# A change to a kernel

A Trainium2 kernel in Tile for eight cores. Each change is traced through the code before it is run; then its result is given, and at the end why.

## The inputs

From the reference program:

~~~python
kernel_name = 'mk_seq_preln_d1_jaxref_r4_71f852'
_drawn_inputs = setup_float32
def setup_float32(seed: int=0):
    np.random.seed(seed)
    _w = jnp.asarray
    def _L0_attn_setup():
        import jax, jax.numpy as jnp
        import numpy as np
        D_MODEL = 256
        N_HEADS = 16
        D_K = D_MODEL // N_HEADS
        SEQ = 1024
        BATCH = 2
        LOCAL_WINDOW = 128
        SCALE = 1.0 / float(np.sqrt(D_K))
        INIT = 1.0 / float(np.sqrt(D_MODEL))
        def _local_mask(seq_len: int) -> jnp.ndarray:
            i = jnp.arange(seq_len)[:, None]
            j = jnp.arange(seq_len)[None, :]
            return (j <= i) & (j >= i - LOCAL_WINDOW)
        key = jax.random.key(0)
        ks = jax.random.split(key, 9)
        mk = lambda k: jax.random.normal(k, (D_MODEL, D_MODEL), dtype=jnp.float32) * INIT
        return {'x': jax.random.normal(ks[0], (BATCH, SEQ, D_MODEL), dtype=jnp.float32), 'Wq': mk(ks[1]), 'bq': jnp.zeros((D_MODEL,), jnp.float32), 'Wk': mk(ks[2]), 'bk': jnp.zeros((D_MODEL,), jnp.float32), 'Wv': mk(ks[3]), 'bv': jnp.zeros((D_MODEL,), jnp.float32), 'Wo': mk(ks[4]), 'bo': jnp.zeros((D_MODEL,), jnp.float32)}
    _L0_attn_in = _L0_attn_setup()
    def _L0_ffn_setup():
        import jax, jax.numpy as jnp
        import numpy as np
        key = jax.random.key(0)
        kx, kw = jax.random.split(key)
        x = jax.random.normal(kx, (32, 1024, 256), dtype=jnp.float32)
        weight = jax.random.normal(kw, (256, 256), dtype=jnp.float32) * 0.01
        return {'x': x, 'weight': weight}
    _L0_ffn_in = _L0_ffn_setup()
    _d = {'L0_attn_x': _L0_attn_in['x'], 'L0_attn_Wq': _L0_attn_in['Wq'], 'L0_attn_bq': _L0_attn_in['bq'], 'L0_attn_Wk': _L0_attn_in['Wk'], 'L0_attn_bk': _L0_attn_in['bk'], 'L0_attn_Wv': _L0_attn_in['Wv'], 'L0_attn_bv': _L0_attn_in['bv'], 'L0_attn_Wo': _L0_attn_in['Wo'], 'L0_attn_bo': _L0_attn_in['bo'], 'L0_ffn_weight': _L0_ffn_in['weight']}
    _x0 = _d['L0_attn_x']
    _d['L0_attn_x'] = jax.random.normal(jax.random.fold_in(jax.random.key(0), 1), (8, 1024, 256), dtype=_x0.dtype)
    del _x0
    return _d
def setup_float32(seed=0):
    import zlib
    import numpy as np
    out = dict(_drawn_inputs(seed))
    spreads = {'L0_attn_bq': (0.0, 0.539),
     'L0_attn_bk': (0.0, 0.8),
     'L0_attn_bv': (0.0, 0.1),
     'L0_attn_bo': (0.0, 0.1)}
    factors = {}
    for name, (base, spread) in spreads.items():
        noise = np.random.default_rng([zlib.crc32(name.encode()), seed]).standard_normal(out[name].shape)
        drawn = base * np.exp(spread * noise) if base else spread * noise
        out[name] = jnp.asarray(drawn.astype(out[name].dtype))
    for name, factor in factors.items():
        out[name] = (out[name] * factor).astype(out[name].dtype)
    return out
def setup_inputs():
    return {k: jnp.asarray(v).astype(jnp.bfloat16) for k, v in setup_float32(0).items()}
~~~

## The kernel

This version passes the check below.

~~~python
import contextlib
from concourse import mybir, bass
import concourse.tile as tile
from concourse.libnrt import (
    TRN2_NUM_CORES_PER_NODE,
    PhysicalAddress,
    get_dma_mask_from_physical,
    logical_to_physical_core_id,
)
from concourse.kernels.custom_comms.operand import DstId, remote_transfer
F32 = mybir.dt.float32
BF16 = mybir.dt.bfloat16
ALU = mybir.AluOpType
ACTF = mybir.ActivationFunctionType
AX = mybir.AxisListType
PS = bass.MemoryType.PSUM
S = 1024
D = 256
H = 16
NT = 8
EPS_LN = 1e-5
EPS_ATT = 1e-9
SCALE = 0.25
CHUNKS = [(0, 2), (2, 2), (4, 2), (6, 1), (7, 1)]
LAG = 2
NWARM = 24
def input_shard_spec():
    return {"L0_attn_x": (("core_a", "core_b", "hbm"), None, None)}
def kernel(tc, ins, outs):
    nc = tc.nc
    x = ins["L0_attn_x"]
    out = outs[0]
    pid = nc.sync.partition_id()
    with (
        tc.sbuf_pool(name="const", bufs=1) as cp,
        tc.sbuf_pool(name="work", bufs=2) as wp,
        tc.tile_pool(name="ps_s", bufs=2, space=PS) as ps_s,
        tc.tile_pool(name="ps_c", bufs=2, space=PS) as ps_c,
        tc.tile_pool(name="ps_m", bufs=2, space=PS) as ps_m,
    ):
        x_sb = cp.tile([128, NT, D], BF16, name="x_sb")
        xr = x[0].rearrange("(t p) d -> p t d", p=128)
        wsrc = {"q": "L0_attn_Wq", "k": "L0_attn_Wk", "v": "L0_attn_Wv", "o": "L0_attn_Wo", "f": "L0_ffn_weight"}
        w_sb = {n: cp.tile([128, 2, D], BF16, name=f"w{n}_sb") for n in wsrc}
        def loadw(eng, n):
            eng.dma_start(out=w_sb[n][:], in_=ins[wsrc[n]].rearrange("(c p) i -> p c i", p=128))
        b6 = cp.tile([6, 128], BF16, name="b6")
        bo = cp.tile([2, D], BF16, name="bo")
        for g in range(2):
            nc.sync.dma_start(out=x_sb[:, 2 * g:2 * g + 2], in_=xr[:, 2 * g:2 * g + 2])
        loadw(nc.scalar, "q")
        loadw(nc.scalar, "k")
        for i, n in enumerate("qkv"):
            nc.sync.dma_start(out=b6[2 * i:2 * i + 2, :], in_=ins[f"L0_attn_b{n}"].rearrange("(c p) -> c p", p=128))
        nc.sync.dma_start(out=x_sb[:, 4:8], in_=xr[:, 4:8])
        loadw(nc.sync, "v")
        loadw(nc.sync, "o")
        nc.sync.dma_start(out=bo[:], in_=ins["L0_attn_bo"].rearrange("(o d) -> o d", o=1).broadcast_to([2, D]))
        loadw(nc.sync, "f")
        prs = [cp.tile([128, 2, 2, 256], BF16, name=f"pr{i}") for i in range(4)]
        prl = [cp.tile([128, 2, 2, 2, 128], BF16, name=f"prl{i}") for i in range(2)]
        junk = cp.tile([128, 256], BF16, name="junk")
        nc.vector.memset(junk[:], 0.0)
        warm = cp.tile([1, 2], F32, name="warm")
        nc.vector.memset(warm[:], 0.0)
        nc.scalar.activation(out=warm[:], in_=warm[:], func=ACTF.Exp)
        ident = cp.tile([128, 128], BF16, name="ident")
        nc.gpsimd.memset(ident[:], 1.0)
        nc.gpsimd.affine_select(out=ident[:], in_=ident[:], pattern=[[-1, 128]], compare_op=ALU.is_equal,
                                fill=0.0, base=0, channel_multiplier=1)
        mhalf = cp.tile([128, NT], F32, name="mhalf")
        nc.vector.memset(mhalf[:], -0.5)
        hm = cp.tile([128, 2], F32, name="hm")
        nc.vector.memset(hm[:, 0:1], 0.0)
        for r in range(4):
            nc.vector.memset(hm[32 * r:32 * r + 16, 0:1], 1.0)
        nc.vector.tensor_scalar(out=hm[:, 1:2], in0=hm[:, 0:1], scalar1=-1.0, scalar2=1.0, op0=ALU.mult, op1=ALU.add)
        ones_r = cp.tile([2, 128], BF16, name="ones_r")
        nsel = cp.tile([2, 1], F32, name="nsel")
        nc.vector.memset(nsel[:], -1.0)
        nc.vector.memset(nsel[0:1, :], 0.0)
        nc.vector.memset(ones_r[:], 1.0)
        ones_c = cp.tile([128, 1], BF16, name="ones_c")
        nc.vector.memset(ones_c[:], 1.0)
        xn = cp.tile([128, NT, D], BF16, name="xn")
        xnT = cp.tile([128, 2, S], BF16, name="xnT")
        st = cp.tile([128, NT, 6], F32, name="st1")
        mv = cp.tile([128, NT, 2], F32, name="mv1")
        rs = cp.tile([128, NT], F32, name="rs1")
        def ln_stats(src, t0, n, st, mv, rs):
            for t in range(t0, t0 + n):
                nc.vector.bn_stats(out=st[:, t], in_=src(t))
                nc.vector.bn_aggr(out=mv[:, t], in_=st[:, t])
            ve = wp.tile([128, n], F32, name="lntmp", tag="lntmp")
            nc.vector.tensor_scalar(out=ve[:], in0=mv[:, t0:t0 + n, 1], scalar1=EPS_LN, scalar2=None, op0=ALU.add)
            nc.gpsimd.tensor_tensor(out=rs[:, t0:t0 + n], in0=ve[:], in1=mhalf[:, 0:n], op=ALU.pow)
        def ln_norm(src, dst, t, mv, rs):
            nc.vector.tensor_scalar(out=dst(t), in0=src(t), scalar1=mv[:, t, 0:1], scalar2=rs[:, t:t + 1],
                                    op0=ALU.subtract, op1=ALU.mult)
        xs_ = lambda t: x_sb[:, t]
        xn_ = lambda t: xn[:, t]
        def ln1(g):
            ln_stats(xs_, 2 * g, 2, st, mv, rs)
            for t in (2 * g, 2 * g + 1):
                ln_norm(xs_, xn_, t, mv, rs)
        def ln1_T(g):
            p = ps_m.tile([128, 2, D], BF16, name="pmb", tag="pm")
            for t in (2 * g, 2 * g + 1):
                for ic in range(2):
                    nc.tensor.transpose(p[:, ic, (t - 2 * g) * 128:(t - 2 * g + 1) * 128],
                                        xn[:, t, ic * 128:(ic + 1) * 128], ident[:])
            nc.scalar.copy(out=xnT[:, :, g * 256:(g + 1) * 256], in_=p[:])
        wT = {}
        w_src = dict(w_sb)
        def make_wT(n):
            t = cp.tile([128, 2, D], BF16, name=f"w{n}T")
            p = ps_m.tile([128, 2, D], BF16, name="pmb", tag="pm")
            for ic in range(2):
                for oc in range(2):
                    nc.tensor.transpose(p[:, ic, oc * 128:(oc + 1) * 128],
                                        w_src[n][:, oc, ic * 128:(ic + 1) * 128], ident[:])
            nc.scalar.copy(out=t[:], in_=p[:])
            wT[n] = t
        qT = cp.tile([128, 2, S], BF16, name="qT")
        kTz = cp.tile([128, 2, 16, 2, 64], BF16, name="kTz")
        vbd = cp.tile([128, 16, 8, 34], BF16, name="vbd")
        bcol = cp.tile([128, 6], F32, name="bcol")
        bcolb = cp.tile([128, 6], BF16, name="bcolb")
        bkm = cp.tile([128, 2], F32, name="bkm")
        def proj_qk(hb, oc):
            cs = slice(hb * 512, hb * 512 + 512)
            ks = slice(hb * 8, hb * 8 + 8)
            if True:
                p = ps_m.tile([128, 512], F32, name="pm", tag="pm")
                for ic in range(2):
                    nc.tensor.matmul(p[:], wT["q"][:, ic, oc * 128:(oc + 1) * 128], xnT[:, ic, cs],
                                     start=ic == 0, stop=ic == 1)
                nc.scalar.activation(out=qT[:, oc, cs], in_=p[:], func=ACTF.Identity, bias=bcol[:, oc:oc + 1], scale=1.0)
                p = ps_m.tile([128, 512], F32, name="pm", tag="pm")
                for ic in range(2):
                    nc.tensor.matmul(p[:], wT["k"][:, ic, oc * 128:(oc + 1) * 128], xnT[:, ic, cs],
                                     start=ic == 0, stop=ic == 1)
                pv = p[:].rearrange("p (k c) -> p k c", c=64)
                nc.scalar.activation(out=kTz[:, oc, ks, 0, :], in_=pv, func=ACTF.Identity,
                                     bias=bkm[:, oc:oc + 1], scale=hm[:, 0:1])
                nc.vector.tensor_scalar(out=kTz[:, oc, ks, 1, :], in0=pv, scalar1=bcol[:, 2 + oc:3 + oc],
                                        scalar2=hm[:, 1:2], op0=ALU.add, op1=ALU.mult)
        def proj_v(g):
            p = ps_m.tile([128, 4, 128], F32, name="pm", tag="pm")
            for kk in range(4):
                kap = 4 * g + kk
                for s in range(2):
                    for ic in range(2):
                        rhs = wT["v"][:, ic].rearrange("p (a s d) -> p a s d", s=2, d=16)[:, :, s, :]
                        nc.tensor.matmul(p[64 * s:64 * s + 64, kk].rearrange("p (a d) -> p a d", d=16),
                                         xnT[:, ic, kap * 64:kap * 64 + 64], rhs, start=ic == 0, stop=ic == 1,
                                         skip_group_check=True)
            pv = p[:].rearrange("p k (a d) -> p k a d", d=16)
            nc.scalar.copy(out=vbd[0:64, 4 * g:4 * g + 4, :, 0:16], in_=pv[0:64])
            nc.vector.tensor_copy(vbd[64:128, 4 * g:4 * g + 4, :, 17:33], pv[64:128])
        stack = contextlib.ExitStack()
        stack.enter_context(tc.manual_schedule(engines={mybir.EngineType.PE, mybir.EngineType.DVE,
                                                        mybir.EngineType.Activation, mybir.EngineType.Pool}))
        hot = ps_s.tile([128, 2, 512], F32, name="sc", tag="sc")
        for i in range(NWARM):
            nc.tensor.matmul(hot[:, i % 2, 0:256], junk[:, 0:128], junk[:], start=True, stop=True)
        tri = cp.tile([128, 2, 128], BF16, name="tri")
        msk = cp.tile([128, 2, 64], BF16, name="msk")
        for i, pr in enumerate(prs):
            z = 192 if i % 2 == 0 else 0
            nc.gpsimd.memset(pr[:, :, :, z:z + 64], 0.0)
        ln_stats(xs_, 0, 2, st, mv, rs)
        ln_stats(xs_, 2, 2, st, mv, rs)
        nc.gpsimd.memset(vbd[:, 0:8], 0.0)
        make_wT("q")
        make_wT("k")
        pt = ps_m.tile([128, 512], BF16, name="pmb", tag="pm")
        nc.tensor.transpose(pt[:, 0:6], b6[:], ident[0:6, 0:6])
        nc.vector.tensor_copy(bcol[:], pt[:, 0:6])
        nc.vector.tensor_copy(bcolb[:], pt[:, 0:6])
        nc.vector.tensor_scalar(out=bkm[:], in0=bcol[:, 2:4], scalar1=hm[:, 0:1], scalar2=None, op0=ALU.mult)
        for t in range(4):
            ln_norm(xs_, xn_, t, mv, rs)
        ln1_T(0)
        ln1_T(1)
        nc.gpsimd.memset(tri[:], 1.0)
        nc.gpsimd.affine_select(out=tri[:, 0], in_=tri[:, 0], pattern=[[1, 128]], compare_op=ALU.is_ge,
                                fill=0.0, base=0, channel_multiplier=-1)
        nc.gpsimd.affine_select(out=tri[:, 1], in_=tri[:, 1], pattern=[[-1, 128]], compare_op=ALU.is_ge,
                                fill=0.0, base=0, channel_multiplier=1)
        nc.gpsimd.memset(vbd[0:64, 0:8, :, 16:17], 1.0)
        nc.gpsimd.memset(vbd[64:128, 0:8, :, 33:34], 1.0)
        ln_stats(xs_, 4, 2, st, mv, rs)
        ln_stats(xs_, 6, 2, st, mv, rs)
        for s in range(2):
            nc.vector.tensor_copy(msk[64 * s:64 * s + 64], tri[64 * s:64 * s + 64, :, 64 * s:64 * s + 64])
        nc.gpsimd.memset(vbd[:, 8:16], 0.0)
        nc.gpsimd.memset(vbd[0:64, 8:16, :, 16:17], 1.0)
        nc.gpsimd.memset(vbd[64:128, 8:16, :, 33:34], 1.0)
        for pr in prl:
            nc.gpsimd.memset(pr[:, :, 1, :, 0:64], 0.0)
        for oc in range(2):
            proj_qk(0, oc)
        pcs = {}
        started = set()
        rden = cp.tile([128, NT, H], F32, name="rden")
        def get_pc(j):
            if j not in pcs:
                pcs[j] = ps_c.tile([128, 512], F32, name="pc", tag="pc")
            return pcs[j]
        NG = 4 * (NT - 1) + 2
        def group(g):
            return (g // 4, g % 4 // 2, g % 2) if g < 4 * (NT - 1) else (NT - 1, g - 4 * (NT - 1), None)
        def scores(g, sc):
            t, rp, b = group(g)
            if b is not None:
                us = [(o, 2 * t + b, 192 * o, 192) for o in range(2)]
            else:
                us = [(o, 2 * t, 128 * o, 128) for o in range(2)] + [(o, 2 * t + 1, 256 + 64 * o, 64) for o in range(2)]
            for (o, kap, off, w) in us:
                for i in range(2):
                    r = 2 * rp + i
                    nc.tensor.matmul(sc[:, i, off:off + w],
                                     kTz[32 * r:32 * r + 32, o, kap].rearrange("p s c -> p (s c)"),
                                     qT[32 * r:32 * r + 32, o, 64 * kap:64 * kap + w], start=True, stop=True)
        def mask(eng, ap, which, n):
            eng.tensor_tensor(out=ap, in0=ap, in1=msk[:, which].unsqueeze(1).broadcast_to([128, n, 64]), op=ALU.mult)
        def exp_mask(g, sc):
            t, rp, b = group(g)
            if b is not None:
                pr = prs[g % len(prs)]
                z = 64 * b
                nc.scalar.activation(out=pr[:, :, :, z:z + 192], in_=sc[:, :, 0:384].rearrange("p i (o c) -> p i o c", o=2),
                                     func=ACTF.Exp, scale=SCALE)
                v4 = pr[:].rearrange("p i o c -> p (i o) c")
                mask(nc.vector, v4[:, :, z:z + 64], 0, 4)
                mask(nc.gpsimd, v4[:, :, z + 128:z + 192], 1, 4)
            else:
                pr = prl[rp]
                nc.scalar.activation(out=pr[:, :, 0], in_=sc[:, :, 0:256].rearrange("p i (o c) -> p i o c", o=2),
                                     func=ACTF.Exp, scale=SCALE)
                nc.scalar.activation(out=pr[:, :, 1, :, 64:128],
                                     in_=sc[:, :, 256:384].rearrange("p i (o c) -> p i o c", o=2),
                                     func=ACTF.Exp, scale=SCALE)
                for kp in range(2):
                    for i in range(2):
                        mask(nc.vector, pr[:, i, kp, :, 64 * kp:64 * kp + 64], 0, 2)
        def pv(g):
            t, rp, b = group(g)
            def mm(j, lhsT, kap, p):
                nc.tensor.matmul(get_pc(j)[:, 34 * p:34 * p + 34], lhsT, vbd[:, kap, p],
                                 start=j not in started, stop=True, skip_group_check=True)
                started.add(j)
            if b is not None:
                pr = prs[g % len(prs)]
                for d in range(2):
                    for i in range(2):
                        for o in range(2):
                            mm(t + d, pr[:, i, o, 128 * d:128 * d + 128], 2 * t + b, 4 * o + 2 * rp + i)
            else:
                for kp in range(2):
                    for i in range(2):
                        for o in range(2):
                            mm(t, prl[rp][:, i, kp, o], 2 * t + kp, 4 * o + 2 * rp + i)
        def keep_warm(j):
            nc.tensor.matmul(get_pc(j)[:, 272:512], junk[:, 0:128], junk[:, 0:240], start=False, stop=True,
                             skip_group_check=True)
        y = cp.tile([128, NT, D], F32, name="y")
        zn = cp.tile([128, NT, D], BF16, name="zn")
        st2 = cp.tile([128, NT, 6], F32, name="st2")
        mv2 = cp.tile([128, NT, 2], F32, name="mv2")
        rs2 = cp.tile([128, NT], F32, name="rs2")
        obs = [cp.tile([128, n, D], BF16, name=f"ob{c}") for c, (j0, n) in enumerate(CHUNKS)]
        evs = [cp.tile([128, 8, n, D], BF16, name=f"every{c}") for c, (j0, n) in enumerate(CHUNKS)]
        chunk_of = {j0 + i: (c, i) for c, (j0, n) in enumerate(CHUNKS) for i in range(n)}
        cns = {}
        brow2 = cp.tile([2, D], BF16, name="brow2")
        def tail_a1(j):
            pc = pcs[j][:, 0:272].rearrange("p (h e) -> p h e", e=17)
            nc.vector.reciprocal(out=rden[:, j], in_=pc[:, :, 16])
            cn = wp.tile([128, H, 16], BF16, name="cn", tag="cn")
            nc.vector.tensor_tensor(out=cn[:], in0=pc[:, :, 0:16],
                                    in1=rden[:, j].unsqueeze(2).broadcast_to([128, H, 16]), op=ALU.mult)
            cns[j] = cn
        def tail_a2(j):
            cn = cns[j]
            p = ps_m.tile([128, 2, 128], BF16, name="pmb", tag="pm")
            cnf = cn[:].rearrange("p h d -> p (h d)")
            for ic in range(2):
                nc.tensor.transpose(p[:, ic], cnf[:, ic * 128:(ic + 1) * 128], ident[:])
            cT = wp.tile([128, 2, 128], BF16, name="cT", tag="cT")
            nc.vector.tensor_copy(cT[:], p[:])
            cns[j] = cT
        def tail_b(j):
            cT = cns[j]
            p = ps_m.tile([128, 256], F32, name="pm", tag="pm")
            nc.tensor.matmul(p[:], ones_r[:], brow2[:], start=True, stop=False)
            for ic in range(2):
                nc.tensor.matmul(p[:], cT[:, ic], wT["o"][:, ic], start=False, stop=ic == 1)
            nc.vector.tensor_tensor(out=y[:, j], in0=p[:], in1=x_sb[:, j], op=ALU.add)
            ln_stats(lambda t: y[:, t], j, 1, st2, mv2, rs2)
        def tail_c1(j):
            ln_norm(lambda t: y[:, t], lambda t: zn[:, t], j, mv2, rs2)
        def tail_c2(j):
            p = ps_m.tile([128, 2, 128], BF16, name="pmb", tag="pm")
            for ic in range(2):
                nc.tensor.transpose(p[:, ic], zn[:, j, ic * 128:(ic + 1) * 128], ident[:])
            zT = wp.tile([128, 2, 128], BF16, name="zT", tag="zT")
            nc.vector.tensor_copy(zT[:], p[:])
            cns[j] = zT
        def tail_d(j):
            zT = cns.pop(j)
            p = ps_m.tile([128, 256], F32, name="pm", tag="pm")
            for ic in range(2):
                nc.tensor.matmul(p[:], zT[:, ic], wT["f"][:, ic], start=ic == 0, stop=ic == 1)
            c, i = chunk_of[j]
            nc.vector.tensor_tensor(out=obs[c][:, i], in0=p[:], in1=y[:, j], op=ALU.add)
        def signs():
            a = cp.tile([128, 2, D], BF16, name="wf_s")
            b = cp.tile([128, 2, D], BF16, name="wf_n")
            nc.vector.tensor_scalar(out=a[:], in0=w_sb["f"][:], scalar1=0.0, scalar2=None, op0=ALU.is_gt)
            nc.vector.tensor_scalar(out=b[:], in0=w_sb["f"][:], scalar1=0.0, scalar2=None, op0=ALU.is_lt)
            nc.vector.tensor_tensor(out=a[:], in0=a[:], in1=b[:], op=ALU.subtract)
            w_src["f"] = a
        sx = cp.tile([128, 2], BF16, name="sx")
        sv = cp.tile([128, 2], BF16, name="sv")
        svf = cp.tile([128, 2], F32, name="svf")
        brow = cp.tile([2, D], F32, name="brow")
        brow_h = cp.tile([2, D], BF16, name="brow_h")
        def bias_1():
            p = ps_m.tile([128, 512], F32, name="pm", tag="pm")
            for ic in range(2):
                for t in range(NT):
                    nc.tensor.matmul(p[:, ic:ic + 1], xn[:, t, ic * 128:(ic + 1) * 128], ones_c[:],
                                     start=t == 0, stop=t == NT - 1)
            nc.vector.tensor_copy(sx[:], p[:, 0:2])
        def bias_2():
            p = ps_m.tile([128, 512], F32, name="pm", tag="pm")
            for oc in range(2):
                for ic in range(2):
                    nc.tensor.matmul(p[:, oc:oc + 1], wT["v"][:, ic, oc * 128:(oc + 1) * 128], sx[:, ic:ic + 1],
                                     start=ic == 0, stop=ic == 1)
            nc.vector.scalar_tensor_tensor(out=svf[:], in0=bcol[:, 4:6], scalar=float(S), in1=p[:, 0:2],
                                           op0=ALU.mult, op1=ALU.add)
            nc.vector.tensor_scalar(out=sv[:], in0=svf[:], scalar1=EPS_ATT, scalar2=None, op0=ALU.mult)
        def bias_3():
            p = ps_m.tile([128, 512], F32, name="pm", tag="pm")
            for i, (col, c) in enumerate([(bcolb, 4), (bcolb, 5), (sv, 0), (sv, 1)]):
                nc.tensor.matmul(p[0:2, 0:D], col[:, c:c + 1].broadcast_to([128, 2]), wT["o"][:, c % 2, :],
                                 start=i == 0, stop=i == 3)
            nc.vector.tensor_tensor(out=brow[:], in0=p[0:2, 0:D], in1=bo[:], op=ALU.add)
            nc.vector.tensor_copy(brow_h[:], brow[:])
            nc.vector.scalar_tensor_tensor(out=brow2[:], in0=brow_h[:], scalar=nsel[:], in1=brow[:],
                                           op0=ALU.mult, op1=ALU.add)
        extra = {i: [] for i in range(80)}
        def norm_T(g):
            for t in (2 * g, 2 * g + 1):
                ln_norm(xs_, xn_, t, mv, rs)
            ln1_T(g)
        extra[0] += [lambda: make_wT("v"), lambda: proj_v(0)]
        extra[1] += [lambda: norm_T(2)]
        extra[2] += [lambda: norm_T(3)]
        extra[3] += [lambda: proj_qk(1, 0)]
        extra[4] += [lambda: proj_qk(1, 1)]
        extra[5] += [bias_1, lambda: make_wT("o")]
        extra[6] += [lambda: proj_v(1)]
        extra[7] += [bias_2, signs, lambda: make_wT("f")]
        extra[9] += [bias_3]
        extra[11] += [lambda: proj_v(2)]
        extra[13] += [lambda: proj_v(3)]
        with tc.collective(replica_groups=[list(range(8))], shared_outs=[e[:] for e in evs], sems=len(CHUNKS)) as tcc:
            def send(c):
                j0, n = CHUNKS[c]
                if c == 0:
                    tcc.wait_entry_barrier(synchronizes=[evs[0][:]])
                for arm in tc.SwitchCoreId([mybir.EngineType.Pool], n=2 * TRN2_NUM_CORES_PER_NODE):
                    rank = arm.logical % 8
                    base = arm.logical - rank
                    phys = [logical_to_physical_core_id(base + r, arm.node_id_4 & 1, trn_type="TRN2")
                            for r in range(8)]
                    if rank:
                        pa = PhysicalAddress.from_phys(phys[0])
                        tcc.remote_dma_fused([remote_transfer(
                            dst_ids=[DstId(rid=pa.rid, pnc=pa.pnc)],
                            dma_engine_mask=get_dma_mask_from_physical(phys[rank], phys[0]),
                            remote_sem=tcc.sems[c].sem,
                            src=obs[c][:], dst=evs[c][:, rank])])
                    else:
                        total = sum(bin(get_dma_mask_from_physical(phys[r], phys[0])).count("1") for r in range(1, 8))
                        tcc.wait_inc(tcc.sems[c], total, acquire=[evs[c][:]])
                with tc.If(pid == 0):
                    nc.sync.dma_start(out=out[0].rearrange("(t p) d -> p t d", p=128)[:, j0:j0 + n], in_=obs[c][:])
                    for i in range(n):
                        nc.sync.dma_start(out=out.rearrange("r (t p) d -> p r t d", p=128)[:, 1:8, j0 + i],
                                          in_=evs[c][:, 1:8, i])
            done_g = {}
            for j in range(NT):
                done_g[j] = (4 * j + 3 if j < NT - 1 else NG - 1) + LAG
            tails = {}
            steps = ((tail_a1, 0), (tail_a2, 2), (tail_b, 6), (tail_c1, 7), (tail_c2, 9), (tail_d, 11))
            for j in range(NT):
                for f, off in steps:
                    slot = done_g[j] + off
                    tails.setdefault(slot, []).append((f, j))
                c, i = chunk_of[j]
                if i == CHUNKS[c][1] - 1:
                    tails[slot].append((lambda j: send(chunk_of[j][0]), j))
            for g in range(NG + LAG + 16):
                if g < NG:
                    sc = ps_s.tile([128, 2, 512], F32, name="sc", tag="sc")
                    scores(g, sc)
                if 0 <= g - LAG < NG:
                    pv(g - LAG)
                    if started and g < NG - 2:
                        keep_warm(max(started))
                for f, j in tails.get(g, []):
                    f(j)
                if g < NG:
                    exp_mask(g, sc)
                for f in extra[g]:
                    f()
        stack.close()
~~~

## The check

Each version is built for the chip and then run in the instruction-level simulator with its race detector on. The run must end, and the outputs must be finite and agree with the reference within bounds. A version can fail by a data race, a semaphore race, a deadlock, NaN or inf, wrong values, a read of memory that it has not written, or a refusal by the build. The simulator fills memory that was never written with NaN and refuses most reads of bytes that still belong to an earlier tile. Tile gives a tile its slot at its first write; tiles of one tag take their slots in the order in which the code first writes them, while other ready work may be reordered; a deadlock over slots is found when the kernel is built.

## Change 1, to the kernel above

~~~diff
--- before.py
+++ after.py
@@ -44,17 +44,20 @@
         w_sb = {n: cp.tile([128, 2, D], BF16, name=f"w{n}_sb") for n in wsrc}
         def loadw(eng, n):
             eng.dma_start(out=w_sb[n][:], in_=ins[wsrc[n]].rearrange("(c p) i -> p c i", p=128))
-        b6 = cp.tile([6, 128], BF16, name="b6")
+        brows = {n: cp.tile([1, D], BF16, name=f"b{n}row") for n in "qkv"}
         bo = cp.tile([2, D], BF16, name="bo")
-        for g in range(2):
-            nc.sync.dma_start(out=x_sb[:, 2 * g:2 * g + 2], in_=xr[:, 2 * g:2 * g + 2])
+        def loadb(n):
+            nc.sync.dma_start(out=brows[n][:], in_=ins[f"L0_attn_b{n}"].rearrange("(o d) -> o d", o=1))
+        nc.sync.dma_start(out=x_sb[:, 0:2], in_=xr[:, 0:2])
         loadw(nc.scalar, "q")
         loadw(nc.scalar, "k")
-        for i, n in enumerate("qkv"):
-            nc.sync.dma_start(out=b6[2 * i:2 * i + 2, :], in_=ins[f"L0_attn_b{n}"].rearrange("(c p) -> c p", p=128))
+        nc.sync.dma_start(out=x_sb[:, 2:4], in_=xr[:, 2:4])
+        loadb("q")
+        loadb("k")
+        loadw(nc.sync, "v")
         nc.sync.dma_start(out=x_sb[:, 4:8], in_=xr[:, 4:8])
-        loadw(nc.sync, "v")
         loadw(nc.sync, "o")
+        loadb("v")
         nc.sync.dma_start(out=bo[:], in_=ins["L0_attn_bo"].rearrange("(o d) -> o d", o=1).broadcast_to([2, D]))
         loadw(nc.sync, "f")
         prs = [cp.tile([128, 2, 2, 256], BF16, name=f"pr{i}") for i in range(4)]
@@ -75,11 +78,11 @@
         for r in range(4):
             nc.vector.memset(hm[32 * r:32 * r + 16, 0:1], 1.0)
         nc.vector.tensor_scalar(out=hm[:, 1:2], in0=hm[:, 0:1], scalar1=-1.0, scalar2=1.0, op0=ALU.mult, op1=ALU.add)
-        ones_r = cp.tile([2, 128], BF16, name="ones_r")
+        ones_r = cp.tile([2, 256], BF16, name="ones_r")
+        nc.vector.memset(ones_r[:], 1.0)
         nsel = cp.tile([2, 1], F32, name="nsel")
         nc.vector.memset(nsel[:], -1.0)
         nc.vector.memset(nsel[0:1, :], 0.0)
-        nc.vector.memset(ones_r[:], 1.0)
         ones_c = cp.tile([128, 1], BF16, name="ones_c")
         nc.vector.memset(ones_c[:], 1.0)
         xn = cp.tile([128, NT, D], BF16, name="xn")
@@ -99,17 +102,6 @@
                                     op0=ALU.subtract, op1=ALU.mult)
         xs_ = lambda t: x_sb[:, t]
         xn_ = lambda t: xn[:, t]
-        def ln1(g):
-            ln_stats(xs_, 2 * g, 2, st, mv, rs)
-            for t in (2 * g, 2 * g + 1):
-                ln_norm(xs_, xn_, t, mv, rs)
-        def ln1_T(g):
-            p = ps_m.tile([128, 2, D], BF16, name="pmb", tag="pm")
-            for t in (2 * g, 2 * g + 1):
-                for ic in range(2):
-                    nc.tensor.transpose(p[:, ic, (t - 2 * g) * 128:(t - 2 * g + 1) * 128],
-                                        xn[:, t, ic * 128:(ic + 1) * 128], ident[:])
-            nc.scalar.copy(out=xnT[:, :, g * 256:(g + 1) * 256], in_=p[:])
         wT = {}
         w_src = dict(w_sb)
         def make_wT(n):
@@ -122,42 +114,55 @@
             nc.scalar.copy(out=t[:], in_=p[:])
             wT[n] = t
         qT = cp.tile([128, 2, S], BF16, name="qT")
-        kTz = cp.tile([128, 2, 16, 2, 64], BF16, name="kTz")
+        kraw = cp.tile([128, 4, 2, 256], BF16, name="kraw")
+        kTz = cp.tile([128, 2, 2, S], BF16, name="kTz")
         vbd = cp.tile([128, 16, 8, 34], BF16, name="vbd")
-        bcol = cp.tile([128, 6], F32, name="bcol")
-        bcolb = cp.tile([128, 6], BF16, name="bcolb")
-        bkm = cp.tile([128, 2], F32, name="bkm")
-        def proj_qk(hb, oc):
-            cs = slice(hb * 512, hb * 512 + 512)
-            ks = slice(hb * 8, hb * 8 + 8)
-            if True:
-                p = ps_m.tile([128, 512], F32, name="pm", tag="pm")
+        bcolb = cp.tile([128, 2], BF16, name="bcolb")
+        def ph_stats(p):
+            ln_stats(xs_, 2 * p, 2, st, mv, rs)
+        def ph_norm(p):
+            for t in (2 * p, 2 * p + 1):
+                ln_norm(xs_, xn_, t, mv, rs)
+        def ph_T(p):
+            ps = ps_m.tile([128, 2, D], BF16, name="pmb", tag="pm")
+            for t in (2 * p, 2 * p + 1):
                 for ic in range(2):
-                    nc.tensor.matmul(p[:], wT["q"][:, ic, oc * 128:(oc + 1) * 128], xnT[:, ic, cs],
-                                     start=ic == 0, stop=ic == 1)
-                nc.scalar.activation(out=qT[:, oc, cs], in_=p[:], func=ACTF.Identity, bias=bcol[:, oc:oc + 1], scale=1.0)
-                p = ps_m.tile([128, 512], F32, name="pm", tag="pm")
+                    nc.tensor.transpose(ps[:, ic, (t - 2 * p) * 128:(t - 2 * p + 1) * 128],
+                                        xn[:, t, ic * 128:(ic + 1) * 128], ident[:])
+            nc.scalar.copy(out=xnT[:, :, p * 256:(p + 1) * 256], in_=ps[:])
+        def proj(n, p):
+            ps = ps_m.tile([128, 2, 256], F32, name="pm", tag="pm")
+            for oc in range(2):
                 for ic in range(2):
-                    nc.tensor.matmul(p[:], wT["k"][:, ic, oc * 128:(oc + 1) * 128], xnT[:, ic, cs],
-                                     start=ic == 0, stop=ic == 1)
-                pv = p[:].rearrange("p (k c) -> p k c", c=64)
-                nc.scalar.activation(out=kTz[:, oc, ks, 0, :], in_=pv, func=ACTF.Identity,
-                                     bias=bkm[:, oc:oc + 1], scale=hm[:, 0:1])
-                nc.vector.tensor_scalar(out=kTz[:, oc, ks, 1, :], in0=pv, scalar1=bcol[:, 2 + oc:3 + oc],
-                                        scalar2=hm[:, 1:2], op0=ALU.add, op1=ALU.mult)
-        def proj_v(g):
-            p = ps_m.tile([128, 4, 128], F32, name="pm", tag="pm")
+                    nc.tensor.matmul(ps[:, oc], wT[n][:, ic, oc * 128:(oc + 1) * 128],
+                                     xnT[:, ic, p * 256:(p + 1) * 256], start=ic == 0, stop=False)
+                nc.tensor.matmul(ps[:, oc], brows[n][:, oc * 128:(oc + 1) * 128], ones_r[0:1, :],
+                                 start=False, stop=True)
+            return ps
+        def ph_q(p):
+            nc.scalar.copy(out=qT[:, :, p * 256:(p + 1) * 256], in_=proj("q", p)[:])
+        def ph_k(p):
+            nc.scalar.copy(out=kraw[:, p], in_=proj("k", p)[:])
+            for s in range(2):
+                nc.vector.tensor_scalar(out=kTz[:, s, :, p * 256:(p + 1) * 256], in0=kraw[:, p],
+                                        scalar1=hm[:, s:s + 1], scalar2=None, op0=ALU.mult)
+        def ph_v(p):
+            ps = ps_m.tile([128, 4, 128], F32, name="pm", tag="pm")
             for kk in range(4):
-                kap = 4 * g + kk
-                for s in range(2):
-                    for ic in range(2):
+                kap = 4 * p + kk
+                for ic in range(2):
+                    for s in range(2):
                         rhs = wT["v"][:, ic].rearrange("p (a s d) -> p a s d", s=2, d=16)[:, :, s, :]
-                        nc.tensor.matmul(p[64 * s:64 * s + 64, kk].rearrange("p (a d) -> p a d", d=16),
+                        nc.tensor.matmul(ps[64 * s:64 * s + 64, kk].rearrange("p (a d) -> p a d", d=16),
                                          xnT[:, ic, kap * 64:kap * 64 + 64], rhs, start=ic == 0, stop=ic == 1,
                                          skip_group_check=True)
-            pv = p[:].rearrange("p k (a d) -> p k a d", d=16)
-            nc.scalar.copy(out=vbd[0:64, 4 * g:4 * g + 4, :, 0:16], in_=pv[0:64])
-            nc.vector.tensor_copy(vbd[64:128, 4 * g:4 * g + 4, :, 17:33], pv[64:128])
+            pv_ = ps[:].rearrange("p k (a d) -> p k a d", d=16)
+            for s in range(2):
+                dst = vbd[64 * s:64 * s + 64, 4 * p:4 * p + 4, :, 17 * s:17 * s + 16]
+                if p % 2 == 0:
+                    nc.scalar.copy(out=dst, in_=pv_[64 * s:64 * s + 64])
+                else:
+                    nc.vector.tensor_copy(dst, pv_[64 * s:64 * s + 64])
         stack = contextlib.ExitStack()
         stack.enter_context(tc.manual_schedule(engines={mybir.EngineType.PE, mybir.EngineType.DVE,
                                                         mybir.EngineType.Activation, mybir.EngineType.Pool}))
@@ -166,41 +171,37 @@
             nc.tensor.matmul(hot[:, i % 2, 0:256], junk[:, 0:128], junk[:], start=True, stop=True)
         tri = cp.tile([128, 2, 128], BF16, name="tri")
         msk = cp.tile([128, 2, 64], BF16, name="msk")
-        for i, pr in enumerate(prs):
-            z = 192 if i % 2 == 0 else 0
-            nc.gpsimd.memset(pr[:, :, :, z:z + 64], 0.0)
-        ln_stats(xs_, 0, 2, st, mv, rs)
-        ln_stats(xs_, 2, 2, st, mv, rs)
-        nc.gpsimd.memset(vbd[:, 0:8], 0.0)
         make_wT("q")
         make_wT("k")
-        pt = ps_m.tile([128, 512], BF16, name="pmb", tag="pm")
-        nc.tensor.transpose(pt[:, 0:6], b6[:], ident[0:6, 0:6])
-        nc.vector.tensor_copy(bcol[:], pt[:, 0:6])
-        nc.vector.tensor_copy(bcolb[:], pt[:, 0:6])
-        nc.vector.tensor_scalar(out=bkm[:], in0=bcol[:, 2:4], scalar1=hm[:, 0:1], scalar2=None, op0=ALU.mult)
-        for t in range(4):
-            ln_norm(xs_, xn_, t, mv, rs)
-        ln1_T(0)
-        ln1_T(1)
+        def fill(n):
+            for i in range(n):
+                nc.tensor.matmul(hot[:, i % 2, 0:256], junk[:, 0:128], junk[:], start=True, stop=True)
+        ph_stats(0)
         nc.gpsimd.memset(tri[:], 1.0)
         nc.gpsimd.affine_select(out=tri[:, 0], in_=tri[:, 0], pattern=[[1, 128]], compare_op=ALU.is_ge,
                                 fill=0.0, base=0, channel_multiplier=-1)
         nc.gpsimd.affine_select(out=tri[:, 1], in_=tri[:, 1], pattern=[[-1, 128]], compare_op=ALU.is_ge,
                                 fill=0.0, base=0, channel_multiplier=1)
-        nc.gpsimd.memset(vbd[0:64, 0:8, :, 16:17], 1.0)
-        nc.gpsimd.memset(vbd[64:128, 0:8, :, 33:34], 1.0)
-        ln_stats(xs_, 4, 2, st, mv, rs)
-        ln_stats(xs_, 6, 2, st, mv, rs)
+        for i, pr in enumerate(prs):
+            z = 192 if i % 2 == 0 else 0
+            nc.gpsimd.memset(pr[:, :, :, z:z + 64], 0.0)
+        def vbd_blank(p):
+            ks = slice(4 * p, 4 * p + 4)
+            nc.gpsimd.memset(vbd[:, ks], 0.0)
+            nc.gpsimd.memset(vbd[0:64, ks, :, 16:17], 1.0)
+            nc.gpsimd.memset(vbd[64:128, ks, :, 33:34], 1.0)
+        fill(6)
+        ph_norm(0)
+        ph_stats(1)
+        vbd_blank(0)
+        ph_T(0)
+        fill(4)
+        ph_q(0)
+        ph_k(0)
         for s in range(2):
             nc.vector.tensor_copy(msk[64 * s:64 * s + 64], tri[64 * s:64 * s + 64, :, 64 * s:64 * s + 64])
-        nc.gpsimd.memset(vbd[:, 8:16], 0.0)
-        nc.gpsimd.memset(vbd[0:64, 8:16, :, 16:17], 1.0)
-        nc.gpsimd.memset(vbd[64:128, 8:16, :, 33:34], 1.0)
-        for pr in prl:
-            nc.gpsimd.memset(pr[:, :, 1, :, 0:64], 0.0)
-        for oc in range(2):
-            proj_qk(0, oc)
+        ph_norm(1)
+        ph_T(1)
         pcs = {}
         started = set()
         rden = cp.tile([128, NT, H], F32, name="rden")
@@ -221,7 +222,7 @@
                 for i in range(2):
                     r = 2 * rp + i
                     nc.tensor.matmul(sc[:, i, off:off + w],
-                                     kTz[32 * r:32 * r + 32, o, kap].rearrange("p s c -> p (s c)"),
+                                     kTz[32 * r:32 * r + 32, :, o, 64 * kap:64 * kap + 64],
                                      qT[32 * r:32 * r + 32, o, 64 * kap:64 * kap + w], start=True, stop=True)
         def mask(eng, ap, which, n):
             eng.tensor_tensor(out=ap, in0=ap, in1=msk[:, which].unsqueeze(1).broadcast_to([128, n, 64]), op=ALU.mult)
@@ -288,13 +289,13 @@
             cnf = cn[:].rearrange("p h d -> p (h d)")
             for ic in range(2):
                 nc.tensor.transpose(p[:, ic], cnf[:, ic * 128:(ic + 1) * 128], ident[:])
-            cT = wp.tile([128, 2, 128], BF16, name="cT", tag="cT")
+            cT = wp.tile([128, 2, 128], BF16, name="cT", tag="cT", bufs=3)
             nc.vector.tensor_copy(cT[:], p[:])
             cns[j] = cT
         def tail_b(j):
             cT = cns[j]
             p = ps_m.tile([128, 256], F32, name="pm", tag="pm")
-            nc.tensor.matmul(p[:], ones_r[:], brow2[:], start=True, stop=False)
+            nc.tensor.matmul(p[:], ones_r[:, 0:128], brow2[:], start=True, stop=False)
             for ic in range(2):
                 nc.tensor.matmul(p[:], cT[:, ic], wT["o"][:, ic], start=False, stop=ic == 1)
             nc.vector.tensor_tensor(out=y[:, j], in0=p[:], in1=x_sb[:, j], op=ALU.add)
@@ -340,34 +341,44 @@
                 for ic in range(2):
                     nc.tensor.matmul(p[:, oc:oc + 1], wT["v"][:, ic, oc * 128:(oc + 1) * 128], sx[:, ic:ic + 1],
                                      start=ic == 0, stop=ic == 1)
-            nc.vector.scalar_tensor_tensor(out=svf[:], in0=bcol[:, 4:6], scalar=float(S), in1=p[:, 0:2],
+                nc.tensor.matmul(p[:, 2 + oc:3 + oc], brows["v"][:, oc * 128:(oc + 1) * 128], ones_r[0:1, 0:1],
+                                 start=True, stop=True)
+            nc.vector.tensor_copy(bcolb[:], p[:, 2:4])
+            nc.vector.scalar_tensor_tensor(out=svf[:], in0=bcolb[:], scalar=float(S), in1=p[:, 0:2],
                                            op0=ALU.mult, op1=ALU.add)
             nc.vector.tensor_scalar(out=sv[:], in0=svf[:], scalar1=EPS_ATT, scalar2=None, op0=ALU.mult)
         def bias_3():
             p = ps_m.tile([128, 512], F32, name="pm", tag="pm")
-            for i, (col, c) in enumerate([(bcolb, 4), (bcolb, 5), (sv, 0), (sv, 1)]):
-                nc.tensor.matmul(p[0:2, 0:D], col[:, c:c + 1].broadcast_to([128, 2]), wT["o"][:, c % 2, :],
+            for i, (col, c) in enumerate([(bcolb, 0), (bcolb, 1), (sv, 0), (sv, 1)]):
+                nc.tensor.matmul(p[0:2, 0:D], col[:, c:c + 1].broadcast_to([128, 2]), wT["o"][:, c, :],
                                  start=i == 0, stop=i == 3)
             nc.vector.tensor_tensor(out=brow[:], in0=p[0:2, 0:D], in1=bo[:], op=ALU.add)
             nc.vector.tensor_copy(brow_h[:], brow[:])
             nc.vector.scalar_tensor_tensor(out=brow2[:], in0=brow_h[:], scalar=nsel[:], in1=brow[:],
                                            op0=ALU.mult, op1=ALU.add)
         extra = {i: [] for i in range(80)}
-        def norm_T(g):
-            for t in (2 * g, 2 * g + 1):
-                ln_norm(xs_, xn_, t, mv, rs)
-            ln1_T(g)
-        extra[0] += [lambda: make_wT("v"), lambda: proj_v(0)]
-        extra[1] += [lambda: norm_T(2)]
-        extra[2] += [lambda: norm_T(3)]
-        extra[3] += [lambda: proj_qk(1, 0)]
-        extra[4] += [lambda: proj_qk(1, 1)]
-        extra[5] += [bias_1, lambda: make_wT("o")]
-        extra[6] += [lambda: proj_v(1)]
-        extra[7] += [bias_2, signs, lambda: make_wT("f")]
-        extra[9] += [bias_3]
-        extra[11] += [lambda: proj_v(2)]
-        extra[13] += [lambda: proj_v(3)]
+        def prl_blank():
+            for pr in prl:
+                nc.gpsimd.memset(pr[:, :, 1, :, 0:64], 0.0)
+        for slot, fs in {
+            0: [lambda: make_wT("v")],
+            1: [lambda: ph_v(0), lambda: ph_q(1)],
+            2: [lambda: ph_k(1), lambda: vbd_blank(1)],
+            3: [lambda: ph_stats(2)],
+            4: [lambda: ph_norm(2), lambda: ph_stats(3)],
+            5: [lambda: ph_T(2)],
+            6: [lambda: ph_q(2), lambda: ph_norm(3)],
+            7: [lambda: ph_v(1), lambda: vbd_blank(2)],
+            8: [lambda: ph_k(2)],
+            9: [lambda: ph_T(3), lambda: make_wT("o")],
+            10: [bias_1, lambda: ph_q(3), lambda: vbd_blank(3)],
+            11: [lambda: ph_k(3)],
+            12: [bias_2, signs, prl_blank],
+            13: [lambda: ph_v(2), lambda: make_wT("f")],
+            14: [bias_3],
+            16: [lambda: ph_v(3)],
+        }.items():
+            extra[slot] += fs
         with tc.collective(replica_groups=[list(range(8))], shared_outs=[e[:] for e in evs], sems=len(CHUNKS)) as tcc:
             def send(c):
                 j0, n = CHUNKS[c]
@@ -400,7 +411,7 @@
             steps = ((tail_a1, 0), (tail_a2, 2), (tail_b, 6), (tail_c1, 7), (tail_c2, 9), (tail_d, 11))
             for j in range(NT):
                 for f, off in steps:
-                    slot = done_g[j] + off
+                    slot = done_g[j] + off + (4 if j == 0 and off > 2 else 0)
                     tails.setdefault(slot, []).append((f, j))
                 c, i = chunk_of[j]
                 if i == CHUNKS[c][1] - 1:
@@ -413,6 +424,7 @@
                     pv(g - LAG)
                     if started and g < NG - 2:
                         keep_warm(max(started))
+                        keep_warm(max(started))
                 for f, j in tails.get(g, []):
                     f(j)
                 if g < NG:
~~~

### Trace

1. The diff, in order.
 - Loads: `b6` becomes three `[1, 256]` rows `brows`; the sync loads are reordered.
 - `ones_r` grows to `[2, 256]`, and its memset moves up.
 - `ln1`, `ln1_T`, `proj_qk`, `proj_v`, `bcol` and `bkm` go. `ph_*`, `proj` and `kraw` arrive. `kTz` becomes `[128, 2(s), 2(oc), 1024]`, and `bcolb` becomes `[128, 2]`.
 - The prologue is reordered, with `fill` writing `hot`, and `vbd_blank` per four key blocks.
 - `scores` takes a three-dimensional `lhsT`.
 - Tag `cT` gets `bufs=3`; `tail_b` slices `ones_r`.
 - `bias_2` makes the v-bias columns by matmul; `bias_3` reindexes.
 - A new `extra` table; j=0 tails with `off > 2` move by 4; `keep_warm` runs twice.

2. Names. Is a removed name still read? `bcol` was read in `proj_qk`, `bias_2` and the prologue, all replaced. `bias_3` now indexes `bcolb` with c = 0, 1, within its two columns. `b6`, `norm_T` and `ln1_T` have no reader left. Closed.

3. `proj`: `ps` is `[128, 2, 256]` F32, which is 2048 bytes, one bank. For oc=0 the matmuls are start, accumulate, then `brows[n][:, 0:128]` (K=1, M=128) against `ones_r[0:1, :]` (N=256), start False. Only then does oc=1 start. Its start clears the bank's written bits, as the Trainium skill states for PSUM, but not data, and oc=0 needs no further accumulation. The bias reaches every token. `ones_r[0:1, :]` is filled over all 256 columns by the earlier memset. `brows` q and k come from the DMAs `loadb("q")` and `loadb("k")`. Operands are bf16 in SBUF with F32 output in PSUM. The result is q plus bias.

4. `ph_k`: ACT copies `ps` to `kraw[:, p]`, shape `[128, 2, 256]`; DVE multiplies by `hm[:, s:s+1]` into `kTz[:, s, :, 256p:256p+256]`, the same shape. The old code gave (k+b)·hm per half, so values match. In `scores`, `kTz[32r:32r+32, :, o, 64kap:64kap+64]` walks s then c: 128 stationary columns in the former order. Steps are 2048 elements for s and 1 for c, with the partition in dim 0 only. Is this legal as a stationary operand? It is one start and step/count pairs per partition, which the engine's operand form holds. Whether the builder insists on a flattened weight is not on the page; the two dimensions cannot be merged. This stays a residual risk, without a line that refuses it.

5. `ph_v` swaps loops: per kk the order is (ic0,s0) start, (ic0,s1) start, (ic1,s0), (ic1,s1). Two groups are open in one bank. Does the second start clear the first's bits? s=0 writes partitions 0-63 and s=1 writes 64-127: quadrants 0-1 against 2-3. The Trainium skill's PSUM page makes the zero region per bank and quadrant, so the groups are independent. The next kk starts only after both ended. Destination columns are 0:16 and 17:33, leaving the ones at 16 and 33. Closed by the quadrants.

6. Producers before consumers, in program order. Step g runs scores(g), pv(g-2), tails, exp, extra.
 - First trip: scores(0) reads q columns 0:192 and k 0:64, phase 0, from the prologue. scores(2), whose b is 0, and scores(1), ending at 256, stay inside it. scores(4) (t=1) reads q to 320: `ph_q(1)` is in extra[1].
 - pv(0) at step 2 reads `vbd` block 0: `ph_v(0)` is in extra[1], after `make_wT("v")` in extra[0].
 - Middle: scores(8) needs k phase 1, from extra[2]. scores(12) needs q phase 2, columns 384:576, from extra[6], fed by `ph_T(2)` at 5, norm at 4 and stats at 3. pv(8) at step 10 needs `ph_v(1)`, at 7, with its blank at 2.
 - Later: scores(16) needs k phase 2, at 8. pv(16) at 18 needs `ph_v(2)`, at 13. scores(20) reads q to 832, phase 3, at 10, after `ph_T(3)` at 9 and norm at 6. scores(24) needs k phase 3, at 11. pv(24) at 26 needs `ph_v(3)`, at 16, blanked at 10.
 - Last: g=28 uses `prl`, blanked at 12.
 All precede.

7. `prs` memsets precede the first exp on Pool, and `msk` is copied before exp_mask(0). `tri` is written on Pool before that copy in code; Tile orders the cross-engine read.

8. Bias chain. `bias_1` at 10 reads all of `xn`, finished at 6. `bias_2` at 12: columns 0, 2, 1, 3 are each completed before the next start. The row matmul (M=128, N=1) puts the v bias in columns 2:4, finite and exactly bf16. `scalar_tensor_tensor` reads one SBUF tensor and one PSUM tensor, which is permitted. `bias_3` at 14 needs `wT["o"]` from 9, and writes `brow2`. tail_b(0) runs at 5+6+4=15 and tail_b(1) at 9+6=15, both after 14. Without the shift tail_b(0) would come at 11; the shift closes it.

9. Slots for `cT`: cT(0) at 7, cT(1) at 11. In step 15 the list is tail_b(0), tail_b(1), tail_a2(2), so j order frees two before the third; three slots suffice. zT(0) and zT(1) are both written at 18, filling two slots; tail_d for both is at 20; zT(2) is at 22. `cn` lives two steps, at 5-7 and 9-11. `lntmp` at 15 takes two, each read by the Pool power directly after. For `pm`, every helper evacuates its tile before the next allocation. With all waits pointing back in program order, is a cycle possible? `ph_q` and `ph_k` evaluate `proj` before the copy, so none appears.

10. `hot` keeps its `sc` slot through `fill(4)`; scores(0) takes the other slot, scores(1) waits only for finished PE work. Banks: 4 + 2 + 2 = 8, unchanged.

11. Send: chunk 0 is appended at j=1's slot 20, after tail_d(0) at 5+11+4=20 and tail_d(1) in the list. `obs[0]` is whole before it leaves. Semaphores in `send` are unaltered.

12. The second `keep_warm` adds 0·0 into columns 272:512 of a started, still live `pc`; `tail_a1` reads only 0:272. After step 5 frees pc0, pv(4) at 6 writes pc2, as required. K=1 and K=128 matmuls share a bank in `proj`; they run on one in-order PE stream as one accumulation group. Collision is a fact of different row tiles of one tiling mode, and these tile heights differ, as in `tail_b` with K=2.

13. Forecast: every new buffer has its writer ahead of its reader, the quadrant split protects the swapped loop, and the shifted j=0 tail follows `bias_3`. The riskiest new access is the stationary `kTz[32r:32r+32, :, o, ...]`; its order is right and its partitions sit in dim 0. The version is expected to pass, the remaining doubt being builder acceptance.

Verdict before the run: it passes the check (chance of passing: 83 in 100).

### Result

The version was refused by the build.

~~~text
AssertionError: matmul: the stationary operand (lhsT) lowers to [[4096, 32], [2048, 2], [1, 64]], which must be a [K, M] pattern with exactly one free dimension (got 3 dims including the partition dim); slice or rearrange lhsT so its free dims merge (the compiler back end: "RHS AP can only have one free dimension")
~~~

## Trying a fix

Step 4 named this unmergeable stationary read as a doubt. In [[4096, 32], [2048, 2], [1, 64]] the partition step is 4096, the s step 2048, and 64 is c's count; merging needs 64 as the s step. Storing c directly under s supplies that; every other lhsT already complies.

~~~diff
--- before.py
+++ after.py
@@ -116,5 +116,5 @@
         qT = cp.tile([128, 2, S], BF16, name="qT")
         kraw = cp.tile([128, 4, 2, 256], BF16, name="kraw")
-        kTz = cp.tile([128, 2, 2, S], BF16, name="kTz")
+        kTz = cp.tile([128, 2, 16, 2, 64], BF16, name="kTz")
         vbd = cp.tile([128, 16, 8, 34], BF16, name="vbd")
         bcolb = cp.tile([128, 2], BF16, name="bcolb")
@@ -145,5 +145,6 @@
             nc.scalar.copy(out=kraw[:, p], in_=proj("k", p)[:])
             for s in range(2):
-                nc.vector.tensor_scalar(out=kTz[:, s, :, p * 256:(p + 1) * 256], in0=kraw[:, p],
+                nc.vector.tensor_scalar(out=kTz[:, :, 4 * p:4 * p + 4, s, :],
+                                        in0=kraw[:, p].rearrange("p o (k c) -> p o k c", c=64),
                                         scalar1=hm[:, s:s + 1], scalar2=None, op0=ALU.mult)
         def ph_v(p):
@@ -223,5 +224,5 @@
                     r = 2 * rp + i
                     nc.tensor.matmul(sc[:, i, off:off + w],
-                                     kTz[32 * r:32 * r + 32, :, o, 64 * kap:64 * kap + 64],
+                                 kTz[32 * r:32 * r + 32, o, kap].rearrange("p s c -> p (s c)"),
                                      qT[32 * r:32 * r + 32, o, 64 * kap:64 * kap + w], start=True, stop=True)
         def mask(eng, ap, which, n):
~~~

Within one o and kap, s now steps 64 elements over 64 values of c, so `scores` gets one run of 128 columns. `kTz` still holds 4096 elements per partition. Both sides of the `ph_k` multiply are [128, 2, 4, 64], three free dimensions, as `exp_mask` already uses. No producer moves. The main remaining risks lie in code the refusal hid: the `bufs=3` argument of `cT`, the swapped groups of `ph_v`, and the tail slots. Chance of passing: 85 in 100.

The patched version passed the check.

The pass confirms that the build takes the flattened operand, and that `cT`'s `bufs=3`, the swapped groups of `ph_v` and the shifted tails, all hidden by the refusal, hold in this check; the patched version was not run on a chip. The patch cures the fault for the check. It adds no order and gives up only the change's (s, oc, token) layout of `kTz`; `kraw`, `ph_k` and the new schedule stay. No other place needs mending for the check.

## Why change 1 failed

The rule comes from the message: for this matmul the stationary operand must be a [K, M] pattern with exactly one free dimension, so the dimensions left by a slice must merge. The code before the change met it by storing s next to c for each `o` and `kap`, so `rearrange("p s c -> p (s c)")` gave one run of 128 columns. The patched version moves the scattered pattern to the VectorE output in `ph_k`, which this build accepts.

On a chip. The build refuses this version, so no program exists and nothing reaches a chip.

The trace in hindsight. Step 4 reached the operand and its steps and said "the two dimensions cannot be merged". It then reasoned that the pattern "is one start and step/count pairs per partition, which the engine's operand form holds", and left the builder's view as "a residual risk". That general form was taken to cover the stationary operand without a check. The removed line `kTz[32 * r:32 * r + 32, o, kap].rearrange("p s c -> p (s c)")` was the clue: the passing code flattened s and c, and its other stationary operands each have one free dimension once unit dimensions go. Step 13 named this access as the riskiest and still forecast a pass.

Step 12 spoke of "K=1 and K=128 matmuls" and leaned on different tile heights; the Trainium skill's PSUM page warns of different row tiles of one tiling mode sharing a bank, and the step took that warning as a clearance for the mixture. The patched version keeps `proj` and passed the check, which settles nothing about the chip on this point.

To carry over. When a change re-lays a tensor used as a matmul's stationary operand, write out the lowered step and count pairs of the slice: without `perf_mode=DoubleRow`, this builder requires its free dimensions to merge into one.
